# A change to a kernel

A Trainium2 kernel in raw Bass. Each change is traced through the code before it is run; then its result is given, and at the end why.

## The inputs

From the reference program:

~~~python
kernel_name = 'mk_cond_seq_d1_seqx_r4_5a38b0'
_drawn_inputs = setup_inputs
def setup_inputs(seed: int=0):
    np.random.seed(seed)
    _w = jnp.asarray
    def _rec_inputs():
        import jax
        import jax.numpy as jnp
        _rk = jax.random.key(seed)
        x = -0.0003929 + 0.9999 * jax.random.normal(jax.random.fold_in(_rk, 1), (16, 256, 256), jnp.float32)
        _lenS = 256 - jax.random.randint(jax.random.fold_in(_rk, 7), (16,), 0, max(1, 256 // 4) + 1, jnp.int32)
        _lenS2 = 256 - jax.random.randint(jax.random.fold_in(_rk, 8), (16,), 0, max(1, 256 // 4) + 1, jnp.int32)
        cond_256 = -0.0209273 + 1.04763 * jax.random.normal(jax.random.fold_in(_rk, 11), (16, 64), jnp.float32)
        return (x, cond_256)
    x, cond_256 = _rec_inputs()
    def _L0_cond_setup():
        import jax, jax.numpy as jnp
        import numpy as np
        EPS = 1e-06
        def act_quant(x):
            scale = 127.0 / jnp.clip(jnp.max(jnp.abs(x), axis=-1, keepdims=True), 1e-05, None)
            return jnp.clip(jnp.round(x * scale), -128.0, 127.0) / scale
        def weight_quant(w):
            scale = 1.0 / jnp.clip(jnp.mean(jnp.abs(w)), 1e-05, None)
            return jnp.clip(jnp.round(w * scale), -1.0, 1.0) / scale
        key = jax.random.key(seed)
        k0, k1, k2, k3, k4 = jax.random.split(key, 5)
        B, S, D, FF, C = (4, 1024, 256, 1024, 64)
        return {'x': jax.random.normal(k0, (B, S, D), jnp.float32), 'cond': jax.random.normal(k1, (B, C), jnp.float32), 'norm_w': jax.random.normal(k2, (D, C), jnp.float32) * 0.02, 'up_w': jax.random.normal(k3, (2 * FF, D), jnp.float32) * 0.02, 'down_w': jax.random.normal(k4, (D, FF), jnp.float32) * 0.02}
    _L0_cond_all = _L0_cond_setup()
    _L0_cond_in = {k: v for k, v in _L0_cond_all.items() if k in ('norm_w', 'up_w', 'down_w')}
    del _L0_cond_all
    return {'x': x, 'cond_256': cond_256, 'L0_cond_norm_w': _L0_cond_in['norm_w'], 'L0_cond_up_w': _L0_cond_in['up_w'], 'L0_cond_down_w': _L0_cond_in['down_w']}
def setup_inputs(seed=0):
    import zlib
    import numpy as np
    out = dict(_drawn_inputs(seed))
    spreads = {}
    factors = {'cond_256': 8.0, 'L0_cond_norm_w': 8.0}
    for name, (base, spread) in spreads.items():
        noise = np.random.default_rng([zlib.crc32(name.encode()), seed]).standard_normal(out[name].shape)
        drawn = base * np.exp(spread * noise) if base else spread * noise
        out[name] = jnp.asarray(drawn.astype(out[name].dtype))
    for name, factor in factors.items():
        out[name] = (out[name] * factor).astype(out[name].dtype)
    return out
~~~

## The kernel

This version passes the check below.

~~~python
from contextlib import ExitStack
import concourse.bass as bass
from concourse import mybir
P = 128
F32 = mybir.dt.float32
F32R = mybir.dt.float32r
BF16 = mybir.dt.bfloat16
FP16 = mybir.dt.float16
I32 = mybir.dt.int32
ALU = mybir.AluOpType
ACT = mybir.ActivationFunctionType
AX = mybir.AxisListType
EPS = 1e-6
CLIP = 1e-5
QMAX = 127.0
ROUND = 1.5 * 2.0 ** 23
FP16_BIAS = 1536.0
ROUND_FP16 = ROUND + 0x6600
WARM_UP = 9
RSQRT_SEED = float(0x5F3759DF)
RSQRT_STEPS = 3
def gated_ffn(nc, x_rows, x_cols, cond_norm_t, up_t, down_t, out_rows):
    bodies, _, K, body_tokens = x_cols.shape
    batches, _, per_batch, D = x_rows.shape
    C = cond_norm_t.shape[0]
    UP_BLOCKS, BLOCK = up_t.shape[1], up_t.shape[3]
    HALVES = UP_BLOCKS // 2
    FF = HALVES * BLOCK
    FCH = FF // P
    TILES = body_tokens // P
    ROWS = TILES // per_batch
    TOK = per_batch * P
    assert K * P == D and FCH * P == FF and bodies * ROWS == batches
    with ExitStack() as ctx:
        def sb(name, shape, dt):
            return ctx.enter_context(nc.sbuf_tensor(name, shape, dt))
        def psum(name, shape, dt):
            return ctx.enter_context(nc.psum_tensor(name, shape, dt))
        def sem(name):
            return ctx.enter_context(nc.semaphore(name))
        x_sb = sb("x_sb", [P, batches, per_batch, D], F32)
        xt_sb = sb("xt_sb", [P, bodies, K, body_tokens], F32)
        up_sb = sb("up_sb", [P, UP_BLOCKS, K, BLOCK], F32)
        down_sb = sb("down_sb", [P, FCH, D], F32)
        cond_norm_sb = sb("cond_norm_sb", [C, batches + D], F32)
        cond_sb = cond_norm_sb[:, 0:batches]
        norm_sb = cond_norm_sb[:, batches:batches + D].rearrange("c (k p) -> c k p", k=K)
        up_hi = sb("up_hi", [P, UP_BLOCKS, K, BLOCK], F32R)
        up_lo = sb("up_lo", [P, UP_BLOCKS, K, BLOCK], F32R)
        xs_hi = sb("xs_hi", [P, ROWS, K, TOK], F32R)
        xs_lo = sb("xs_lo", [P, ROWS, K, TOK], F32R)
        down_round = sb("down_round", [P, FCH, D], F32)
        down_abs = sb("down_abs", [P, FCH, D], F32)
        down_q = sb("down_q", [P, FCH, D], BF16)
        h_q = sb("h_q", [P, 2, FCH, P], BF16)
        gelu = sb("gelu", [P, HALVES, BLOCK], F32)
        h = sb("h", [P, 2, FF + 1], F32)
        h_round = sb("h_round", [P, 2, FF], F32)
        h_int = sb("h_int", [P, 2, FF], BF16)
        scale_sb = sb("scale_sb", [P, K, batches], F32)
        ones = sb("ones", [P, P], F32)
        round_bias = sb("round_bias", [P, 1], F32)
        last_round_bias = sb("last_round_bias", [P, 1], F32)
        ident = sb("ident", [P, P], FP16)
        warm = sb("warm", [P, BLOCK], BF16)
        square = sb("square", [P, TILES, D], F32)
        sumsq = sb("sumsq", [P, TILES], F32)
        ms = sb("ms", [P, TILES], F32)
        rs = sb("rs", [P, TILES], F32)
        rs_quant = sb("rs_quant", [P, TILES], F32)
        rs_next = sb("rs_next", [P, TILES], F32)
        newton = sb("newton", [P, TILES], F32)
        absmax = sb("absmax", [P, 1], F32)
        rowmax = sb("rowmax", [P, 2], F32)
        inverse = sb("inverse", [P, 1], F32)
        quant = sb("quant", [P, 2], F32)
        dequant = sb("dequant", [P, 2], F32)
        down_sum = sb("down_sum", [P, 1], F32)
        down_mean = sb("down_mean", [P, 1], F32)
        down_scale = sb("down_scale", [P, 1], F32)
        down_factor = sb("down_factor", [P, 1], F32)
        gate_ps = [psum(f"gate_ps{c}", [P, BLOCK], F32) for c in range(HALVES)]
        val_ps = [psum(f"val_ps{c}", [P, BLOCK], F32) for c in range(HALVES)]
        last_turn_ps = [ps[:, :].bitcast(FP16) for ps in gate_ps]
        setup_ps = psum("setup_ps", [P, 512], F32)
        y_ps = [psum(f"y_ps{n}", [P, 512], F32) for n in range(2)]
        cond_loaded = sem("cond_loaded")
        up_loaded = [[sem(f"up_loaded{n}{k}") for k in range(K)] for n in range(UP_BLOCKS)]
        down_loaded = sem("down_loaded")
        xt_first_loaded = sem("xt_first_loaded")
        x_first_loaded = sem("x_first_loaded")
        xt_loaded = sem("xt_loaded")
        x_loaded = sem("x_loaded")
        stored = sem("stored")
        sp_passed = sem("sp_passed")
        pool_passed = sem("pool_passed")
        ones_ready = sem("ones_ready")
        bias_ready = sem("bias_ready")
        warm_ready = sem("warm_ready")
        ident_zero = sem("ident_zero")
        ident_ready = sem("ident_ready")
        scale_ps_ready = sem("scale_ps_ready")
        scale_ready = sem("scale_ready")
        up_hi_ready = sem("up_hi_ready")
        up_lo_ready = sem("up_lo_ready")
        down_sum_ready = sem("down_sum_ready")
        down_sum_ps_ready = sem("down_sum_ps_ready")
        down_step = sem("down_step")
        down_scale_ready = sem("down_scale_ready")
        down_round_ready = sem("down_round_ready")
        down_clip_ready = sem("down_clip_ready")
        down_q_ready = sem("down_q_ready")
        sumsq_ready = sem("sumsq_ready")
        sumsq_late_ready = sem("sumsq_late_ready")
        newton_step = sem("newton_step")
        ms_ready = sem("ms_ready")
        rs_ready = sem("rs_ready")
        xs_hi_ready = sem("xs_hi_ready")
        xs_ready = sem("xs_ready")
        gate_ready = sem("gate_ready")
        val_ready = sem("val_ready")
        gelu_ready = sem("gelu_ready")
        h_ready = sem("h_ready")
        absmax_ready = sem("absmax_ready")
        rowmax_ready = sem("rowmax_ready")
        inverse_ready = sem("inverse_ready")
        quant_ready = sem("quant_ready")
        dequant_ready = sem("dequant_ready")
        round_ready = sem("round_ready")
        h_int_ready = sem("h_int_ready")
        turned = [sem(f"turned{n}") for n in range(2)]
        y_ready = sem("y_ready")
        y_done = sem("y_done")
        last_rounded = [sem(f"last_rounded{c}") for c in range(HALVES)]
        last_turned = [sem(f"last_turned{c}") for c in range(HALVES)]
        last_h_q_ready = [sem(f"last_h_q_ready{c}") for c in range(HALVES)]
        block = ctx.enter_context(nc.Block())
        def wait_alone(engine, semaphore, value, passed):
            engine.wait_ge(semaphore, value)
            engine.sem_inc(passed, 1)
        def of_slot(i, j):
            return i * (TILES // 2) + j // 2
        def before(i, j):
            return (i, j - 1) if j >= 1 else (i - 1, j - 1 + TILES)
        def two_before(i, j):
            return before(*before(i, j))
        @block.sync
        def _(sp):
            def load_body(i):
                sp.wait_ge(xt_loaded, 16 * i)
                sp.wait_ge(x_loaded, 16 * i)
                sp.dma_start(x_sb[:, bass.ds(i * ROWS, ROWS), :, :],
                             x_rows[bass.ds(i * ROWS, ROWS)].rearrange("b p j d -> p b j d"))\
                    .then_inc(x_loaded, 16)
                sp.dma_start(xt_sb[:, bass.ds(i, 1), :, :].rearrange("p o k t -> p (o k t)"),
                             x_cols[bass.ds(i, 1)].rearrange("o p k t -> p (o k t)"))\
                    .then_inc(xt_loaded, 16)
            def store_row(b):
                sp.wait_ge(y_done, (b + 1) * per_batch)
                sp.dma_start(out_rows[bass.ds(b, 1)].rearrange("o p j d -> (o p) (j d)"),
                             x_sb[:, bass.ds(b, 1), :, :].rearrange("p o j d -> p (o j d)")).then_inc(stored, 16)
            def turn(t, slot, reused):
                if reused:
                    wait_alone(sp, y_ready, t - 1, sp_passed)
                wait_alone(sp, h_int_ready, t + 1, sp_passed)
                sp.dma_start_transpose(h_q[:, slot, :, :], h_int[:, slot, :]).then_inc(turned[slot], 16)
            def body(i, first, load, last):
                if load:
                    load_body(i + 2)
                for j in range(TILES):
                    if not (last and j == TILES - 1):
                        turn(i * TILES + j, j % 2, not (first and j < 2))
                    if j % per_batch == 1 and not (first and j == 1):
                        store_row(i * ROWS + j // per_batch - 1)
            sp.dma_start(cond_norm_sb[:, :], cond_norm_t).then_inc(cond_loaded, 16)
            sp.dma_start(xt_sb[:, 0, :, 0:TOK], x_cols[0, :, :, 0:TOK]).then_inc(xt_first_loaded, 16)
            sp.dma_start(x_sb[:, 0, :, :], x_rows[0]).then_inc(x_first_loaded, 16)
            for n in range(UP_BLOCKS):
                for k in range(K):
                    sp.dma_start(up_sb[:, n, k, :], up_t[:, n, k, :]).then_inc(up_loaded[n][k], 16)
            sp.dma_start(xt_sb[:, 0, :, TOK:body_tokens], x_cols[0, :, :, TOK:body_tokens]).then_inc(xt_loaded, 16)
            sp.dma_start(x_sb[:, 1, :, :], x_rows[1]).then_inc(x_loaded, 16)
            sp.dma_start(down_sb[:, :, :], down_t).then_inc(down_loaded, 16)
            load_body(1)
            body(0, True, True, False)
            with sp.Fori(1, bodies - 2) as i:
                body(i, False, True, False)
            body(bodies - 2, False, False, False)
            body(bodies - 1, False, False, True)
            for j in range(per_batch):
                sp.wait_ge(y_done, (batches - 1) * per_batch + j + 1)
                sp.dma_start(out_rows[batches - 1, :, j, :], x_sb[:, batches - 1, j, :]).then_inc(stored, 16)
            sp.wait_ge(stored, 16 * (batches - 1 + per_batch))
        @block.gpsimd
        def _(pool):
            def rsqrt(chain, tiles):
                v, y, w = ms[:, tiles], rs_next[:, tiles], newton[:, tiles]
                steps = 1 + 4 * RSQRT_STEPS
                nc.gpsimd.tensor_scalar(v, sumsq[:, tiles], 1.0 / D, EPS, ALU.mult, ALU.add).then_inc(ms_ready, 1)
                pool_wait(ms_ready, chain + 1)
                nc.gpsimd.tensor_scalar(y.bitcast(I32), v.bitcast(I32), -0.5, RSQRT_SEED, ALU.mult, ALU.add)\
                    .then_inc(newton_step, 1)
                for n in range(RSQRT_STEPS):
                    at = chain * steps + 4 * n
                    pool_wait(newton_step, at + 1)
                    nc.gpsimd.tensor_tensor(w, y, y, ALU.mult).then_inc(newton_step, 1)
                    pool_wait(newton_step, at + 2)
                    nc.gpsimd.tensor_tensor(w, w, v, ALU.mult).then_inc(newton_step, 1)
                    pool_wait(newton_step, at + 3)
                    nc.gpsimd.tensor_scalar(w, w, -0.5, 1.5, ALU.mult, ALU.add).then_inc(newton_step, 1)
                    pool_wait(newton_step, at + 4)
                    nc.gpsimd.tensor_tensor(y, w, y, ALU.mult).then_inc(newton_step, 1)
                pool_wait(newton_step, (chain + 1) * steps)
            def use_rs(tiles):
                nc.gpsimd.tensor_scalar(rs_quant[:, tiles], rs_next[:, tiles], QMAX, None, ALU.mult)\
                    .then_inc(rs_ready, 1)
                nc.gpsimd.tensor_copy(rs[:, tiles], rs_next[:, tiles]).then_inc(rs_ready, 1)
            def pool_wait(semaphore, value):
                wait_alone(pool, semaphore, value, pool_passed)
            nc.gpsimd.memset(round_bias[:, :], ROUND).then_inc(bias_ready, 1)
            nc.gpsimd.memset(last_round_bias[:, :], ROUND_FP16).then_inc(bias_ready, 1)
            nc.gpsimd.memset(warm[:, :], 0.0).then_inc(warm_ready, 1)
            nc.gpsimd.memset(ones[:, :], 1.0).then_inc(ones_ready, 1)
            nc.gpsimd.memset(ident[:, :], 0.0).then_inc(ident_zero, 1)
            pool.wait_ge(ident_zero, 1)
            nc.gpsimd.affine_select(out=ident[:, :], in_=ident[:, :], compare_op=ALU.not_equal, fill=1.0,
                                    base=0, pattern=[[-1, P]], channel_multiplier=1).then_inc(ident_ready, 1)
            early, late = slice(0, TILES // 2), slice(TILES // 2, TILES)
            pool.wait_ge(sumsq_ready, TILES // 2)
            rsqrt(0, early)
            use_rs(early)
            pool.wait_ge(sumsq_late_ready, TILES // 2)
            rsqrt(1, late)
            use_rs(late)
            pool.wait_ge(down_loaded, 16)
            pool.wait_ge(down_scale_ready, 1)
            nc.gpsimd.tensor_scalar(down_round[:, :, :], down_sb[:, :, :], down_scale[:, :], ROUND,
                                    ALU.mult, ALU.add).then_inc(down_round_ready, 1)
            pool.wait_ge(down_clip_ready, 1)
            nc.gpsimd.tensor_scalar(down_q[:, :, :], down_round[:, :, :], 1.0, -ROUND, ALU.mult, ALU.add)\
                .then_inc(down_q_ready, 1)
            with pool.Fori(1, bodies) as i:
                pool_wait(sumsq_ready, (i + 1) * TILES - TILES // 2)
                rsqrt(i + 1, slice(0, TILES))
                pool_wait(quant_ready, i * TILES - TILES // 2)
                use_rs(early)
                pool_wait(quant_ready, i * TILES)
                use_rs(late)
        @block.tensor
        def _(pe):
            def parts(b_slot, j):
                tokens = slice((j % per_batch) * P, (j % per_batch + 1) * P)
                for k in range(K):
                    yield k, xs_hi[:, b_slot, k, tokens], up_hi
                    yield k, xs_hi[:, b_slot, k, tokens], up_lo
                    yield k, xs_lo[:, b_slot, k, tokens], up_hi
            def up_product(out, j, n, done, wait_parts):
                every = list(parts(j // per_batch, j))
                for m, (k, x_part, up_part) in enumerate(every):
                    if wait_parts and m % (len(every) // K) == 0:
                        pe.wait_ge(up_lo_ready, n * K + k + 1)
                    mm = nc.tensor.matmul(out[:, :], x_part, up_part[:, n, k, :],
                                          start=(m == 0), stop=(m == len(every) - 1))
                mm.then_inc(done, 1)
            def gate_half(i, j, c, first):
                t = i * TILES + j
                if not (first and j == 0):
                    pe.wait_ge(gelu_ready, HALVES * (t - 1) + c + 1)
                up_product(gate_ps[c], j, 2 * c, gate_ready, first and j == 0)
            def val_half(i, j, c, first):
                t = i * TILES + j
                if not (first and j == 0):
                    pe.wait_ge(h_ready, HALVES * (t - 1) + c + 1)
                up_product(val_ps[c], j, 2 * c + 1, val_ready, first and j == 0)
            def down_product(i, j, reused):
                t, slot = i * TILES + j, j % 2
                pe.wait_ge(turned[slot], 16 * (of_slot(i, j) + 1))
                if reused:
                    pe.wait_ge(y_done, t - 1)
                for n in range(FCH):
                    mm = nc.tensor.matmul(y_ps[slot][:, 0:D], h_q[:, slot, n, :], down_q[:, n, :],
                                          start=(n == 0), stop=(n == FCH - 1))
                mm.then_inc(y_ready, 1)
            def body(i, first):
                for j in range(TILES):
                    t = i * TILES + j
                    if j % per_batch == 0:
                        pe.wait_ge(xs_ready, i * ROWS + j // per_batch + 1)
                    gate_half(i, j, 0, first)
                    val_half(i, j, 0, first)
                    if first and j == 1:
                        pe.wait_ge(ones_ready, 1)
                        pe.wait_ge(down_sum_ready, 1)
                        nc.tensor.matmul(setup_ps[:, 0:1], ones[:, :], down_sum[:, :], start=True, stop=True)\
                            .then_inc(down_sum_ps_ready, 1)
                    gate_half(i, j, 1, first)
                    if not (first and j < 2):
                        if first and j == 2:
                            pe.wait_ge(down_q_ready, 1)
                        down_product(*two_before(i, j), not (first and j < 4))
                    val_half(i, j, 1, first)
            pe.wait_ge(cond_loaded, 16)
            for k in range(K):
                mm = nc.tensor.matmul(setup_ps[:, k * batches:(k + 1) * batches], norm_sb[:, k, :], cond_sb,
                                      start=True, stop=True)
            mm.then_inc(scale_ps_ready, 1)
            pe.wait_ge(warm_ready, 1)
            for n in range(WARM_UP):
                nc.tensor.matmul(y_ps[0][:, :], warm[:, 0:P], warm[:, :], start=True, stop=True)
            body(0, True)
            with pe.Fori(1, bodies) as i:
                body(i, False)
            down_product(bodies - 1, TILES - 2, True)
            pe.wait_ge(ident_ready, 1)
            slot = (TILES - 1) % 2
            low = h_round[:, slot, :].bitcast(FP16).rearrange("p (f two) -> p f two", two=2)[:, :, 0]
            half = FCH // HALVES
            for c in range(HALVES):
                pe.wait_ge(last_rounded[c], 1)
                for n in range(half):
                    f = c * half + n
                    mm = nc.tensor.transpose(last_turn_ps[c][:, n * P:(n + 1) * P], low[:, f * P:(f + 1) * P],
                                             ident[:, :])
                mm.then_inc(last_turned[c], 1)
            pe.wait_ge(y_done, bodies * TILES - 2)
            for c in range(HALVES):
                pe.wait_ge(last_h_q_ready[c], 1)
                for n in range(half):
                    f = c * half + n
                    mm = nc.tensor.matmul(y_ps[slot][:, 0:D], h_q[:, slot, f, :], down_q[:, f, :],
                                          start=(f == 0), stop=(f == FCH - 1))
            mm.then_inc(y_ready, 1)
        @block.scalar
        def _(act):
            def sum_of_squares(i, j):
                row = x_sb[:, bass.ds(i * ROWS + j // per_batch, 1), j % per_batch, :]\
                    .rearrange("p o d -> p (o d)")
                nc.scalar.activation(square[:, j, :], row, ACT.Square,
                                     accum_out=sumsq[:, j:j + 1]).then_inc(sumsq_ready, 1)
            def gelu_half(i, j, c, first):
                t = i * TILES + j
                act.wait_ge(gate_ready, HALVES * t + c + 1)
                if c == 0 and j in (0, TILES // 2):
                    act.wait_ge(rs_ready, 4 * i + (2 if j == 0 else 4))
                if not (first and j == 0):
                    act.wait_ge(h_ready, HALVES * (t - 1) + c + 1)
                nc.scalar.activation(gelu[:, c, :], gate_ps[c][:, :], ACT.Gelu,
                                     scale=rs[:, j:j + 1]).then_inc(gelu_ready, 1)
            def round_rows(t, slot, reused):
                act.wait_ge(quant_ready, t + 1)
                if reused:
                    act.wait_ge(h_int_ready, t - 1)
                nc.scalar.activation(h_round[:, slot, :], h[:, slot, 0:FF], ACT.Identity,
                                     scale=quant[:, slot:slot + 1], bias=round_bias[:, :])\
                    .then_inc(round_ready, 1)
            def body(i, first, last):
                for j in range(TILES):
                    t = i * TILES + j
                    if j == 2 and not last:
                        act.wait_ge(x_loaded, 16 * (i + 2))
                        act.wait_ge(ms_ready, i + 2)
                    gelu_half(i, j, 0, first)
                    if not (first and j == 0):
                        round_rows(t - 1, (j - 1) % 2, not (first and j < 3))
                    if j == 2 and not last:
                        for n in range(TILES):
                            sum_of_squares(i + 1, n)
                    gelu_half(i, j, 1, first)
                    if first and j == 0:
                        act.wait_ge(down_loaded, 16)
                        nc.scalar.activation(down_abs[:, :, :], down_sb[:, :, :], ACT.Abs,
                                             accum_out=down_sum[:, :]).then_inc(down_sum_ready, 1)
            act.wait_ge(bias_ready, 1)
            nc.scalar.activation(gelu[:, 0, 0:1], round_bias[:, :], ACT.Gelu)
            act.wait_ge(x_first_loaded, 16)
            for j in range(TILES // 2):
                sum_of_squares(0, j)
            for n in range(UP_BLOCKS):
                for k in range(K):
                    act.wait_ge(up_loaded[n][k], 16)
                    nc.scalar.activation(up_hi[:, n, k, :], up_sb[:, n, k, :], ACT.Copy).then_inc(up_hi_ready, 1)
            body(0, True, False)
            with act.Fori(1, bodies - 1) as i:
                body(i, False, False)
            body(bodies - 1, False, True)
            last = bodies * TILES - 1
            slot = last % 2
            act.wait_ge(quant_ready, last + 1)
            act.wait_ge(h_int_ready, last - 1)
            nc.scalar.activation(h_round[:, slot, 0:BLOCK], h[:, slot, 0:BLOCK], ACT.Identity,
                                 scale=quant[:, slot:slot + 1], bias=last_round_bias[:, :])\
                .then_inc(last_rounded[0], 1)
            act.wait_ge(last_turned[0], 1)
            act.wait_ge(y_ready, last - 1)
            nc.scalar.activation(h_q[:, slot, 0:FCH // HALVES, :].rearrange("p n t -> p (n t)"),
                                 last_turn_ps[0][:, 0:BLOCK], ACT.Copy, bias=-FP16_BIAS)\
                .then_inc(last_h_q_ready[0], 1)
        @block.vector
        def _(dve):
            def scaled_parts(i, row, reused):
                b = i * ROWS + row
                if reused:
                    dve.wait_ge(xt_loaded, 16 * (i + 1))
                if reused:
                    dve.wait_ge(val_ready, (b - ROWS + 1) * per_batch * HALVES)
                tokens = slice(row * TOK, (row + 1) * TOK)
                for k in range(K):
                    xt = xt_sb[:, bass.ds(i, 1), k, tokens].rearrange("p o t -> p (o t)")
                    nc.vector.tensor_scalar(xs_hi[:, row, k, :], xt, scale_sb[:, k, bass.ds(b, 1)], None, ALU.mult)\
                        .then_inc(xs_hi_ready, 1)
                for k in range(K):
                    xt = xt_sb[:, bass.ds(i, 1), k, tokens].rearrange("p o t -> p (o t)")
                    dve.wait_ge(xs_hi_ready, b * K + k + 1)
                    ins = nc.vector.scalar_tensor_tensor(xs_lo[:, row, k, :], xt, scale_sb[:, k, bass.ds(b, 1)],
                                                         xs_hi[:, row, k, :].bitcast(F32), ALU.mult, ALU.subtract)
                ins.then_inc(xs_ready, 1)
            def h_half(i, j, c, first):
                t = i * TILES + j
                slot = j % 2
                columns = slice(c * BLOCK, (c + 1) * BLOCK)
                dve.wait_ge(val_ready, HALVES * t + c + 1)
                dve.wait_ge(gelu_ready, HALVES * t + c + 1)
                if c == 0 and not (first and j < 2):
                    dve.wait_ge(round_ready, t - 1)
                nc.vector.tensor_tensor(h[:, slot, columns], val_ps[c][:, :], gelu[:, c, :], ALU.mult)\
                    .then_inc(h_ready, 1)
                dve.wait_ge(h_ready, HALVES * t + c + 1)
                if c == 0:
                    nc.vector.tensor_reduce(h[:, slot, FF:FF + 1], h[:, slot, columns], AX.X, ALU.max,
                                            apply_absolute_value=True).then_inc(absmax_ready, 1)
                else:
                    dve.wait_ge(absmax_ready, HALVES * t + 1)
                    nc.vector.tensor_reduce(absmax[:, :], h[:, slot, BLOCK:FF + 1], AX.X, ALU.max,
                                            apply_absolute_value=True).then_inc(absmax_ready, 1)
            def row_factors(i, j):
                t = i * TILES + j
                slot = j % 2
                dve.wait_ge(absmax_ready, HALVES * (t + 1))
                nc.vector.tensor_scalar(rowmax[:, slot:slot + 1], absmax[:, :], rs[:, j:j + 1], CLIP, ALU.mult, ALU.max)\
                    .then_inc(rowmax_ready, 1)
                if j in (0, TILES // 2):
                    dve.wait_ge(rs_ready, 4 * i + (2 if j == 0 else 4))
                dve.wait_ge(rowmax_ready, t + 1)
                nc.vector.reciprocal(inverse[:, :], rowmax[:, slot:slot + 1]).then_inc(inverse_ready, 1)
                dve.wait_ge(inverse_ready, t + 1)
                nc.vector.tensor_tensor(quant[:, slot:slot + 1], rs_quant[:, j:j + 1], inverse[:, :], ALU.mult)\
                    .then_inc(quant_ready, 1)
            def row_results(t, slot):
                nc.vector.tensor_scalar(dequant[:, slot:slot + 1], rowmax[:, slot:slot + 1], down_factor[:, :],
                                        None, ALU.mult).then_inc(dequant_ready, 1)
            def integers(i, j, reused):
                t, slot = i * TILES + j, j % 2
                dve.wait_ge(round_ready, t + 1)
                if reused:
                    dve.wait_ge(turned[slot], 16 * of_slot(i, j))
                nc.vector.tensor_scalar(h_int[:, slot, :], h_round[:, slot, :], -ROUND, None, ALU.add)\
                    .then_inc(h_int_ready, 1)
            def result(i, j):
                t = i * TILES + j
                row = x_sb[:, bass.ds(i * ROWS + j // per_batch, 1), j % per_batch, :]\
                    .rearrange("p o d -> p (o d)")
                dve.wait_ge(y_ready, t + 1)
                dve.wait_ge(dequant_ready, t + 1)
                nc.vector.scalar_tensor_tensor(row, y_ps[j % 2][:, 0:D], dequant[:, j % 2:j % 2 + 1], row,
                                               ALU.mult, ALU.add).then_inc(y_done, 1)
            def body(i, first, last):
                for j in range(TILES):
                    t = i * TILES + j
                    h_half(i, j, 0, first)
                    if not (first and j == 0):
                        integers(*before(i, j), not (first and j < 3))
                        row_results(t - 1, (j - 1) % 2)
                    if first and j == 1:
                        dve.wait_ge(down_round_ready, 1)
                        nc.vector.tensor_scalar(down_round[:, :, :], down_round[:, :, :], ROUND + 1.0, ROUND - 1.0,
                                                ALU.min, ALU.max).then_inc(down_clip_ready, 1)
                    if first and j == 0:
                        dve.wait_ge(x_loaded, 16)
                        for n in range(TILES // 2, TILES):
                            row = x_sb[:, n // per_batch, n % per_batch, :]
                            nc.vector.tensor_tensor_reduce(square[:, n, :], row, row, 1.0, 0.0, ALU.mult, ALU.add,
                                                           sumsq[:, n:n + 1]).then_inc(sumsq_late_ready, 1)
                    if j == 0:
                        if first:
                            dve.wait_ge(xt_loaded, 16)
                        scaled_parts(i, 1, not first)
                    if j == per_batch and not last:
                        scaled_parts(i + 1, 0, True)
                    h_half(i, j, 1, first)
                    row_factors(i, j)
                    if last and j == TILES - 1:
                        slot = j % 2
                        dve.wait_ge(quant_ready, bodies * TILES)
                        dve.wait_ge(h_int_ready, bodies * TILES - 2)
                        nc.vector.tensor_scalar(h_round[:, slot, BLOCK:FF], h[:, slot, BLOCK:FF],
                                                quant[:, slot:slot + 1], ROUND_FP16, ALU.mult, ALU.add)\
                            .then_inc(last_rounded[1], 1)
                    if first and j == 0:
                        down_weights_scale()
                    if not (first and j < 2):
                        result(*two_before(i, j))
            def down_weights_scale():
                dve.wait_ge(down_sum_ps_ready, 1)
                nc.vector.tensor_scalar(down_mean[:, :], setup_ps[:, 0:1], 1.0 / (FF * D), CLIP, ALU.mult, ALU.max)\
                    .then_inc(down_step, 1)
                dve.wait_ge(down_step, 1)
                nc.vector.reciprocal(down_scale[:, :], down_mean[:, :]).then_inc(down_scale_ready, 1)
                nc.vector.tensor_scalar(down_factor[:, :], down_mean[:, :], 1.0 / QMAX, None, ALU.mult)\
                    .then_inc(down_step, 1)
                dve.wait_ge(down_step, 2)
            dve.wait_ge(scale_ps_ready, 1)
            nc.vector.tensor_scalar(scale_sb[:, :, :].rearrange("p k b -> p (k b)"), setup_ps[:, 0:K * batches],
                                    1.0, None, ALU.add).then_inc(scale_ready, 1)
            dve.wait_ge(scale_ready, 1)
            dve.wait_ge(xt_first_loaded, 16)
            scaled_parts(0, 0, False)
            for n in range(UP_BLOCKS):
                for k in range(K):
                    dve.wait_ge(up_hi_ready, n * K + k + 1)
                    nc.vector.tensor_tensor(up_lo[:, n, k, :], up_sb[:, n, k, :], up_hi[:, n, k, :].bitcast(F32),
                                            ALU.subtract).then_inc(up_lo_ready, 1)
            body(0, True, False)
            with dve.Fori(1, bodies - 1) as i:
                body(i, False, False)
            body(bodies - 1, False, True)
            last = bodies * TILES - 1
            dve.wait_ge(y_done, last - 1)
            row_results(last, last % 2)
            result(bodies - 1, TILES - 2)
            dve.wait_ge(last_turned[1], 1)
            dve.wait_ge(y_ready, last - 1)
            nc.vector.tensor_scalar(h_q[:, last % 2, FCH // HALVES:FCH, :].rearrange("p n t -> p (n t)"),
                                    last_turn_ps[1][:, 0:BLOCK], -FP16_BIAS, None, ALU.add)\
                .then_inc(last_h_q_ready[1], 1)
            result(bodies - 1, TILES - 1)
def kernel(x, cond_256, L0_cond_norm_w, L0_cond_up_w, L0_cond_down_w):
    import numpy as np
    import concourse.bacc as bacc
    from concourse.bass_utils import run_bass_kernel_spmd
    x, cond, norm_w, up_w, down_w = (np.asarray(a) for a in (x, cond_256, L0_cond_norm_w, L0_cond_up_w,
                                                             L0_cond_down_w))
    batches, seq, d = x.shape
    ff = down_w.shape[1]
    per_batch, k, half, body_rows = seq // P, d // P, ff // 2, 2
    x_rows = x.reshape(batches, P, per_batch, d)
    x_cols = x_rows.reshape(batches // body_rows, body_rows, P, per_batch, k, P).transpose(0, 5, 4, 1, 3, 2)
    x_cols = x_cols.reshape(batches // body_rows, P, k, body_rows * seq)
    up_t = up_w.reshape(2, 2, half, k, P)[::-1].transpose(4, 1, 0, 3, 2).reshape(P, 4, k, half)
    down_t = down_w.reshape(d, ff // P, P).transpose(2, 1, 0)
    cond_norm_t = np.concatenate([cond.T, norm_w.T], axis=1)
    arrays = {"x_rows": x_rows, "x_cols": x_cols, "cond_norm_t": cond_norm_t, "up_t": up_t, "down_t": down_t}
    arrays = {name: np.ascontiguousarray(a) for name, a in arrays.items()}
    nc = bacc.Bacc("TRN2", target_bir_lowering=False, num_devices=1)
    args = [nc.dram_tensor(name, a.shape, mybir.dt.from_np(a.dtype), kind="ExternalInput").ap()
            for name, a in arrays.items()]
    out = nc.dram_tensor("y_rows", x_rows.shape, F32, kind="ExternalOutput").ap()
    gated_ffn(nc, *args, out)
    r = run_bass_kernel_spmd(nc, [arrays], core_ids=[0])
    return r.results[0]["y_rows"].reshape(batches, seq, d)
~~~

## The check

Each version is built for the chip and then run in the instruction-level simulator with its race detector on. The run must end, and the outputs must be finite and agree with the reference within bounds. A version can fail by a data race, a semaphore race, a deadlock, NaN or inf, wrong values, a read of memory that it has not written, or a refusal by the build. The simulator fills memory that was never written with NaN and refuses most reads of bytes that still belong to an earlier tile.

## Change 1, to the kernel above

~~~diff
--- before.py
+++ after.py
@@ -111,7 +111,6 @@
         down_clip_ready = sem("down_clip_ready")
         down_q_ready = sem("down_q_ready")
         sumsq_ready = sem("sumsq_ready")
-        sumsq_late_ready = sem("sumsq_late_ready")
         newton_step = sem("newton_step")
         ms_ready = sem("ms_ready")
         rs_ready = sem("rs_ready")
@@ -178,9 +177,9 @@
             for n in range(UP_BLOCKS):
                 for k in range(K):
                     sp.dma_start(up_sb[:, n, k, :], up_t[:, n, k, :]).then_inc(up_loaded[n][k], 16)
+            sp.dma_start(down_sb[:, :, :], down_t).then_inc(down_loaded, 16)
             sp.dma_start(xt_sb[:, 0, :, TOK:body_tokens], x_cols[0, :, :, TOK:body_tokens]).then_inc(xt_loaded, 16)
             sp.dma_start(x_sb[:, 1, :, :], x_rows[1]).then_inc(x_loaded, 16)
-            sp.dma_start(down_sb[:, :, :], down_t).then_inc(down_loaded, 16)
             load_body(1)
             body(0, True, True, False)
             with sp.Fori(1, bodies - 2) as i:
@@ -229,16 +228,13 @@
             pool.wait_ge(sumsq_ready, TILES // 2)
             rsqrt(0, early)
             use_rs(early)
-            pool.wait_ge(sumsq_late_ready, TILES // 2)
-            rsqrt(1, late)
-            use_rs(late)
             pool.wait_ge(down_loaded, 16)
             pool.wait_ge(down_scale_ready, 1)
             nc.gpsimd.tensor_scalar(down_round[:, :, :], down_sb[:, :, :], down_scale[:, :], ROUND,
                                     ALU.mult, ALU.add).then_inc(down_round_ready, 1)
-            pool.wait_ge(down_clip_ready, 1)
-            nc.gpsimd.tensor_scalar(down_q[:, :, :], down_round[:, :, :], 1.0, -ROUND, ALU.mult, ALU.add)\
-                .then_inc(down_q_ready, 1)
+            pool.wait_ge(sumsq_ready, TILES)
+            rsqrt(1, late)
+            use_rs(late)
             with pool.Fori(1, bodies) as i:
                 pool_wait(sumsq_ready, (i + 1) * TILES - TILES // 2)
                 rsqrt(i + 1, slice(0, TILES))
@@ -365,11 +361,19 @@
                     if j == 2 and not last:
                         for n in range(TILES):
                             sum_of_squares(i + 1, n)
+                    if first and j == 1:
+                        act.wait_ge(x_loaded, 16)
+                        for n in range(TILES // 2, TILES):
+                            sum_of_squares(i, n)
                     gelu_half(i, j, 1, first)
                     if first and j == 0:
                         act.wait_ge(down_loaded, 16)
                         nc.scalar.activation(down_abs[:, :, :], down_sb[:, :, :], ACT.Abs,
                                              accum_out=down_sum[:, :]).then_inc(down_sum_ready, 1)
+                    if first and j == 1:
+                        act.wait_ge(down_clip_ready, 1)
+                        nc.scalar.activation(down_q[:, :, :], down_round[:, :, :], ACT.Copy, bias=-ROUND)\
+                            .then_inc(down_q_ready, 1)
             act.wait_ge(bias_ready, 1)
             nc.scalar.activation(gelu[:, 0, 0:1], round_bias[:, :], ACT.Gelu)
             act.wait_ge(x_first_loaded, 16)
@@ -474,16 +478,8 @@
                         dve.wait_ge(down_round_ready, 1)
                         nc.vector.tensor_scalar(down_round[:, :, :], down_round[:, :, :], ROUND + 1.0, ROUND - 1.0,
                                                 ALU.min, ALU.max).then_inc(down_clip_ready, 1)
-                    if first and j == 0:
-                        dve.wait_ge(x_loaded, 16)
-                        for n in range(TILES // 2, TILES):
-                            row = x_sb[:, n // per_batch, n % per_batch, :]
-                            nc.vector.tensor_tensor_reduce(square[:, n, :], row, row, 1.0, 0.0, ALU.mult, ALU.add,
-                                                           sumsq[:, n:n + 1]).then_inc(sumsq_late_ready, 1)
-                    if j == 0:
-                        if first:
-                            dve.wait_ge(xt_loaded, 16)
-                        scaled_parts(i, 1, not first)
+                    if j == 0 and not first:
+                        scaled_parts(i, 1, True)
                     if j == per_batch and not last:
                         scaled_parts(i + 1, 0, True)
                     h_half(i, j, 1, first)
@@ -497,6 +493,8 @@
                             .then_inc(last_rounded[1], 1)
                     if first and j == 0:
                         down_weights_scale()
+                        dve.wait_ge(xt_loaded, 16)
+                        scaled_parts(i, 1, False)
                     if not (first and j < 2):
                         result(*two_before(i, j))
             def down_weights_scale():
~~~

### Trace

**Step 1, the hunks in order.**
- Semaphore list: `sumsq_late_ready` is removed.
- SP: the `down_sb` load (`down_loaded`) moves ahead of the second `xt_sb` load and the `x_sb[:, 1]` load.
- Pool setup: the chain-1 `rsqrt(1, late)` and `use_rs(late)` move after `down_round`. They now wait on `sumsq_ready, TILES`. The write of `down_q` and its `down_clip_ready` wait leave Pool.
- ACT, first body, j == 1: a wait `x_loaded` 16, then `sum_of_squares(0, 2)` and `(0, 3)`, which write `square` and `sumsq[:, 2:4]` and increment `sumsq_ready`. After `gelu_half(.., 1, ..)` comes a wait on `down_clip_ready`, then a Copy of `down_round` into `down_q`.
- DVE, first body, j == 0: the late sums and their `x_loaded` wait go. `scaled_parts(0, 1, False)` and its `xt_loaded` wait move after `down_weights_scale()`.

**Step 2, numbers.** batches = 16, per_batch = 2, D = 256, K = 2, bodies = 8, TILES = 4, ROWS = 2, HALVES = 2, FCH = 8, BLOCK = 512.

**Step 3, the loads.** Does the reordered SP queue break a count? `down_loaded` has one increment of 16 and its waiters ask for 16. `load_body(1)` still waits `xt_loaded` 16 and `x_loaded` 16 before issuing further increments of either, so a wait at 16 can be met only by the row-1 loads. The new ACT wait `act.wait_ge(x_loaded, 16)` therefore covers `x_sb[:, 1]`, which is what n = 2, 3 read (`j // per_batch` = 1). The full 16 means the data has landed.

**Step 4, the moved scaling on DVE.** `xs_hi_ready` is at 2 after row 0. Row 1 has b = 1, so its waits are `b * K + k + 1` = 3, 4, matching its own two increments. `xs_ready` reaches 2, and PE first asks for 2 at j = 2. Could DVE block before that? `down_weights_scale()` waits `down_sum_ps_ready`, which PE issues at j = 1 after `gate_half(0,1,0)` and `val_half(0,1,0)`. Those need `gelu_ready` 1, `h_ready` 1 and only row 0 of `xs_hi` and `xs_lo`. `down_sum_ready` comes from ACT at j = 0. No cycle there.

**Step 5, ACT at j = 1.** `round_rows(0, ..)` needs `quant_ready` 1, which `row_factors(0, 0)` gives before `down_weights_scale()`. The two sums need only the load. `gelu_half(0,1,1)` needs gate 4 and `h_ready` 2, both reachable. `down_clip_ready` comes from DVE at j = 1 after `integers(0, 0)` (`round_ready` 1, already issued) and `down_round_ready` (Pool, after `down_scale_ready`). `gelu_ready` 4 is issued before ACT parks on the clip, so nothing DVE needs at j = 1 is held back.

**Step 6, the new `down_q` writer.** `nc.scalar.activation(down_q[:, :, :], down_round[:, :, :], ACT.Copy, bias=-ROUND)` reads FP32 SBUF and writes BF16 SBUF with an immediate bias. The clipped values are ROUND-1, ROUND, ROUND+1, so the fp32 affine gives exactly -1, 0, 1, exact in BF16. PE waits `down_q_ready` 1 at j = 2 before its first `down_product`. The operands and the order hold.

**Step 7, chain 1 on Pool.** Early sums take `sumsq_ready` to 2, the late ones to 4. `pool.wait_ge(sumsq_ready, TILES)` asks for 4, so chain 1 reads completed columns 2 and 3. Its `ms_ready` increment makes 2, which ACT needs at j = 2 of body 0 (`i + 2` = 2), and `rs_ready` becomes 4 for `gelu_half(0,2,0)`. ACT's next writes to `sumsq` follow that `ms_ready` wait, so the write-after-read for chain 1 is ordered.

**Step 8, who else counts `sumsq_ready`?** The Pool loop line is unchanged: `pool_wait(sumsq_ready, (i + 1) * TILES - TILES // 2)`. For i = 1 it asks for 2·4 − 2 = 6. Before the change, ACT contributed 2 early sums and then 4 in body 0, a total of 6, because the late pair counted on `sumsq_late_ready`. So 6 meant all four sums of body 1.

After the change the count is 4 before body 0's j == 2 block. There `for n in range(TILES): sum_of_squares(i + 1, n)` takes it to 5, 6, 7, 8. Value 6 arrives when n = 1 completes. `sumsq[:, 2:3]` and `sumsq[:, 3:4]` are written by the increments to 7 and 8.

**Step 9, what Pool does at 6.** `rsqrt(2, slice(0, TILES))` begins with `tensor_scalar(v, sumsq[:, tiles], 1.0 / D, EPS, ...)`, reading columns 0 to 3. Is another wait in between that covers n = 2, 3? There is none: `pool_wait(ms_ready, 3)` comes after this read, and the `quant_ready` waits come after the chain. In the other direction, ACT's guard `act.wait_ge(ms_ready, i + 2)` = 2 was met by chain 1, so it does not hold n = 2, 3 behind chain 2's read. The Trainium skill's architecture overview states that engines have their own streams and meet only through semaphores, so ACT's write of `sumsq[:, 2:4]` and Pool's read are unordered.

**Step 10, middle and last trips.** At i = 4 Pool waits 18, while body 4's sums end at 20. At i = 7 it waits 30 while they end at 32. The shortfall is always two. The likely values are also bad: Pool is idle at the wait and would read the previous body's columns 2 and 3, giving a stale rsqrt for tiles 2 and 3. Those values are finite, because the columns were written earlier.

**Step 11, remaining places.** Rows of `x_sb` are overwritten by `result(0, 2)` only after a chain through ACT's `round_rows(2, ..)`, later on ACT than the sums of row 1. The removed DVE `x_loaded` wait had guarded only the moved sums directly; `result(0, 2)` writes `x_sb[:, 1]` behind `y_ready` 3, which follows ACT's wait for that load. No further fault.

**Step 12, weighing.** The changed code should build and first run through body 0's opening without a cycle. The first fault is met at Pool's loop trip i = 1: the threshold 6 is two short, leaving the `sumsq` read unordered with two ACT writes. Those accesses are unordered on every schedule, and the race detector should report them before wrong values are compared. Increments of `sumsq_ready` all come from ACT in order, so a semaphore race is less fitting. The forecast is a data race on `sumsq`.

Verdict before the run: it fails with a data race (chance of passing: 3 in 100).

### Result

The version failed with a data race.

~~~text
RaceCondition: Single-core race (core 0)
READ(sumsq) without proper synchronization with prior op WRITE(sumsq) which is Activation instruction #25, but this READ is only synchronized with Activation instructions through #24.
Prior Instruction I-901 : ACT Activation out=[dt.float32@square_set+512:[[1024, 128], [1, 256]], dt.float32@sumsq_set+2:[[4, 128], [1, 1]]] in=[dt.float32@x_sb_set+1536:[[8192, 128], [1, 256]], 0, 1, 0] func=ActivationFunctionType.Square  update:S[sumsq_ready]++1
Current Instruction I-360 :  PL TensorScalarPtr out=[dt.float32@ms_set:[[4, 128], [1, 4]]] in=[dt.float32@sumsq_set:[[4, 128], [1, 4]], 0.00390625, 0.000001] op0=AluOpType.mult reverse0=False op1=AluOpType.add reverse1=False apply_transpose=False is_tensor_scalar_addr=False is_scalar_tensor_tensor=False is_tensor_tensor_scan=False negate_second_output=False  update:S[ms_ready]++1
~~~

## Trying a fix

Steps 8 and 9 found it: Pool's read I-360 covers all four `sumsq` columns, while ACT write I-901, #25, fills column 2 from `x_sb_set+1536`, tile 2 of body 1. The wait at 6 covers only #24. Pool's loop must ask for `(i + 1) * TILES`.

~~~diff
--- before.py
+++ after.py
@@ -237,5 +237,5 @@
             use_rs(late)
             with pool.Fori(1, bodies) as i:
-                pool_wait(sumsq_ready, (i + 1) * TILES - TILES // 2)
+                pool_wait(sumsq_ready, (i + 1) * TILES)
                 rsqrt(i + 1, slice(0, TILES))
                 pool_wait(quant_ready, i * TILES - TILES // 2)
~~~

At i = 1 Pool now waits for 8, the count after all four sums of body 1; at i = 7 it waits for 32, exactly ACT's total. No cycle appears: the sums need `ms_ready` 2, which chain 1 supplies before the loop. Later sums wait for the `ms_ready` of the chain before them. The remaining risk is a second fault hidden behind this one, in the moved `down_q` write or row scaling, whose waits hold on recount. Chance of passing: 93 in 100.

The patched version passed the check.

The run confirms the new loop threshold in the simulator: the race is gone and no second fault showed; the patched version was not run on a chip. The patch cures the fault and gives up no part of the change. Pool again starts each chain of its loop after all four sums of that body, as it did before the change. No other threshold on `sumsq_ready` needs mending.

## Why change 1 failed

A wait for a count covers a write only if its threshold reaches that write's own increment, or one ordered after the write, counted from the start of the run. Before the change, the late pair's increments went to `sumsq_late_ready`, so the loop's offset of `TILES // 2` was exact.

A chip could be harmed. The Trainium skill's overview says that engines synchronise only through semaphores, so Pool may take a stale column 2 or 3 and form the wrong `rs` for those tiles. That chip outcome is not run.

The trace in hindsight. The forecast was right, and steps 8 and 9 decided it. The recounts hold: 18 against 20 at i = 4, and 30 against 32 at i = 7. Step 10's stale values remain likely, since the run stopped at the race. The pass of the patched version agrees, in the simulator, with steps 3 to 7 on the load order, the moved `scaled_parts`, the ACT write of `down_q` and the chain-1 order; none of these was tested alone.

To carry over. When increments move from one semaphore onto another, recompute every threshold on both semaphores, including waits in loops that the diff leaves unchanged.
